# A change to a kernel

A Trainium2 kernel in raw Bass. Each change is traced through the code before it is run; then its result is given, and at the end why.

## The inputs

The reference program's inputs, by name, type and shape:

~~~text
x: float32 [32, 64, 1024]
itok_B_0_15: int32 [32]
itok_B_3_7: int32 [32]
L0_cond_weights: float32 [16, 64, 64]
L0_ffn_weight: float32 [1024, 1024]
L0_ffn_lora_A: float32 [8, 1024, 16]
L0_ffn_lora_B: float32 [8, 16, 1024]
L0_ffn_gw1: float32 [32, 1024]
L0_ffn_gb1: float32 [32]
L0_ffn_ln_gamma: float32 [32]
L0_ffn_ln_beta: float32 [32]
L0_ffn_gw2: float32 [8, 32]
L0_ffn_gb2: float32 [8]
L1_cond_weight: float32 [8, 1024, 1024]
L1_ffn_w_gate: float32 [2752, 1024]
L1_ffn_w_up: float32 [2752, 1024]
L1_ffn_w_down: float32 [1024, 2752]
~~~

## The kernel

This version passes the check below. Parts that the changes do not touch are left out, as marked.

~~~python
from contextlib import ExitStack
import concourse.bass as bass
from concourse import mybir
F32 = mybir.dt.float32
F16 = mybir.dt.float16
I8 = mybir.dt.int8
I32 = mybir.dt.int32
U8 = mybir.dt.uint8
I16 = mybir.dt.int16
ALU = mybir.AluOpType
ACT = mybir.ActivationFunctionType
X = mybir.AxisListType.X
ds = bass.ds
P = 128
NB, SEQ, D = 32, 64, 1024
NTOK = NB * SEQ
NT = NTOK // P
KC = D // P
H = D // 2
E, R, GH = 8, 16, 32
# ... lines 21 to 24 left out
INNER = 2752
IC = (INNER + P - 1) // P
LAST = INNER - (IC - 1) * P
GRP = 512
HALF = GRP // 2
NP = IC // 2
# ... lines 31 to 33 left out
ACT_COLS = (NB + 4) * SEQ
# ... lines 35 to 38 left out
ROUND = 1.5 * 2.0 ** 23 + 15360.0
BITS = 15360.0
LN_EPS = 1e-5
Q_EPS = 1e-5
# ... lines 43 to 50 left out
NPIECE = 24
# ... lines 52 to 58 left out
STEPS = ((1, 0, 0, True), (3, 3, 2, True), (4, 4, 1, True), (5, 5, 3, True),
         (0, 1, 0, False), (6, 2, 2, False), (2, 6, 3, False))
def build_program(nc, x, adapter_id, cond_id, cond_w, w0, lora_a, lora_b, gw1, gb1, ln_g, ln_b, gw2, gb2,
                  w1, w_gate, w_up, w_down, out):
    ctx = ExitStack()
    with ctx:
        def sb(name, shape, dt):
            return ctx.enter_context(nc.sbuf_tensor(name, shape, dt))
        def sem(name):
            return ctx.enter_context(nc.semaphore(name))
        w1s_dram = nc.dram_tensor("w1s_scratch", [NADP, KC, P, 2 * D], F16, kind="Internal").ap()
        x1_dram = nc.dram_tensor("x1_scratch", [NTOK, D], F32, kind="Internal").ap()
        wa_dram = nc.dram_tensor("wa_scratch", [NP, P, 2, 7 * H], F16, kind="Internal").ap()
        wb_dram = nc.dram_tensor("wb_scratch", [7, P, NP, H], F16, kind="Internal").ap()
        act_t = sb("act_t", [P, 2, KC, ACT_COLS], F16)
# ... lines 74 to 109 left out
        wq_gate = [view(region_q, 16, [D], F32), view(region_q, 0, [D], F32)]
        wq_up = [view(region_q, 20, [D], F32), view(region_q, 4, [D], F32)]
        wq_down = [view(region_q, 24, [D], F32), view(region_q, 44, [D], F32)]
        wd = view(region_q, 8, [8, H], F16)
        wa = [view(region_q, 28 + 8 * i, [8, H], F16) for i in range(2)]
        gate_s = [view(region_q, 48, [GRP], F32), view(region_w, 77, [GRP], F32)]
        st = [view(region_q, 50 + 8 * i, [8, HALF], F32) for i in range(2)]
        ring = [view(region_q, 14 * i, [2 * 7 * H], F16) for i in range(2)]
        ring_a = [r.rearrange("p (h o k c) -> p h o k c", h=2, o=7, k=KC // 2) for r in ring]
        ring_b = [r[:, 0:NP * H].rearrange("p (t d) -> p t d", t=NP) for r in ring]
        p1_s, u2_s, c22_s, c12_s, c21_s = [view(region_q, 28 + 2 * i, [GRP], F32) for i in range(5)]
        dp1, du2, du5 = [[view(region_q, 28 + 2 * (3 * i + j), [H], F32) for i in range(2)] for j in range(3)]
        t32 = view(region_q, 40, [4, HALF], F32)
# ... lines 123 to 128 stand in the diff
        g1b = sb("g1b", [P, GH], F32)
        lng = sb("lng", [P, GH], F32)
        lnb = sb("lnb", [P, GH], F32)
        g2w = view(region_q, 64, [E * GH], F32)
        g2b = sb("g2b", [P, E], F32)
        iota_i = sb("iota_i", [P, NB], I32)
        part_i = sb("part_i", [P, 1], I32)
        iota = sb("iota", [P, NB], F32)
        stat_g = sb("stat_g", [P, NPIECE_G], F32)
        stat = sb("stat", [P, NPIECE], F32)
# ... lines 139 to 147 stand in the diff
        ids_row_i = view(region_w, 61.0, [NB], I32)[0:NB]
        ids_col_i = view(region_w, 61.125, [1], I32)[0:NB]
        odd_i = view(region_w, 61.15625, [1], I32)[0:NB]
# ... lines 151 to 163 left out
        pair = [ctx.enter_context(nc.psum_tensor(f"pair{i}", [P, D], F32)) for i in range(4)]
        def q_bank(ic, kind):
            return bank16((6, 7, 6 if isinstance(ic, int) and ic < 2 else 4)[kind])
# ... lines 167 to 221 left out
        stat_step = sem("stat_step")
# ... lines 223 to 230 left out
        wq_loaded = [sem(f"wq_loaded{i}") for i in range(6)]
        clipped = [sem(f"clipped{i}") for i in range(3)]
        rounded = [sem(f"rounded{i}") for i in range(3)]
        rounded_odd = sem("rounded_odd")
        zeroed = sem("zeroed")
        q_turned = [sem(f"q_turned{i}") for i in range(3)]
        q_out = [sem(f"q_out{i}") for i in range(3)]
        wa_step = sem("wa_step")
        wa_ready = sem("wa_ready")
        wa_stored = [sem(f"wa_stored{i}") for i in range(2)]
# ... lines 241 to 243 left out
        gu_done = sem("gu_done")
        gate_scaled = sem("gate_scaled")
        prod_done = sem("prod_done")
        st_step = sem("st_step")
        st_ready = sem("st_ready")
        inter_high = sem("inter_high")
        inter_low = sem("inter_low")
        step_loaded = [sem(f"step_loaded{i}") for i in range(2)]
        step_done = sem("step_done")
        gs_done = sem("gs_done")
        p1_copied = sem("p1_copied")
        u2_done = sem("u2_done")
        c22_step = sem("c22_step")
        c12_done = sem("c12_done")
        c21_done = sem("c21_done")
        inter1_done = sem("inter1_done")
# ... lines 260 to 281 left out
        def wait_if(eng, sem, n):
            if not isinstance(n, int) or n > 0:
                eng.wait_ge(sem, n)
        def at(a, i):
# ... lines 286 to 288 left out
            return a[:, ds(i, 1)].rearrange(f"p x {' '.join(names)} -> p (x {names[0]}) {' '.join(names[1:])}")
        def chunked(a):
            return a.rearrange("p (k c) -> p k c", k=KC)
        def field(eng, at, i, hi, least=0):
            return eng.value_load(ixi[0:1, ds(at + i, 1)], min_val=least, max_val=hi)
        def fields(eng, at, n, hi):
            return nc.values_load_multi_w_load_instructions(ixi[0:1, ds(at, n)], engines=(eng.engine,), min_val=0,
                                                            max_val=hi)[1]
        wd_view = w_down.rearrange("(t p) i -> p t i", p=P)
# ... lines 298 to 306 stand in the diff
            eng.dma_start(wq_down[h].rearrange("p (t i) -> p t i", t=KC)[:, :, 0:cols],
                          wd_view[:, :, ds((p + h * NP - 1) * P + P, cols)]).then_inc(wq_loaded[4 + h], 16)
        def store_wa(eng, p, h, n):
            eng.wait_ge(wa_ready, n + 1)
            eng.dma_start(wa_dram[ds(p, 1), :, h].rearrange("a p n -> (a p) n"),
                          wa[h][:, 1:8, :].rearrange("p a b -> p (a b)")).then_inc(wa_stored[h], 16)
        def store_wb(eng, p):
            eng.wait_ge(wb_ready, p + 1)
            eng.dma_start(wb_dram[:, :, ds(p, 1), :].rearrange("o p a d -> p o (a d)"), wd[:, 0:7, :])\
               .then_inc(wb_stored, 16)
        def bank(s, i):
            return pair[2 * s + i // 2][:, (i % 2) * H:(i % 2 + 1) * H]
# ... lines 319 to 327 left out
        def piece_size(p):
            last = NPIECE // 2 - 1
# ... lines 330 to 336 left out
        def _(sp):
# ... lines 338 to 440 left out
            def load_products(q, o):
                wait_if(sp, step_done, q - 1)
                sp.dma_start(ring_b[(q + 1) % 2], wb_dram[o]).then_inc(step_loaded[(q + 1) % 2], 16)
            def load_unit(q, u, s):
                sp.wait_ge(step_done, q - 1)
                sp.dma_start(ring[s], wa_dram[ds(u, 1)].rearrange("a p h n -> (a p) (h n)"))\
                  .then_inc(step_loaded[s], 16)
            def load_res(g):
                for tt in range(TPG):
                    if tt == 0:
                        sp.wait_ge(inter_low, NP * (g + 1))
# ... lines 452 to 454 left out
            def store_out(g, tt, done, n):
                m = TPG * g + tt
                b0 = field(sp, F_PERM, 2 * m, NB - 1)
                b1 = field(sp, F_PERM, 2 * m + 1, NB - 1)
                sp.wait_ge(done, n)
                sp.dma_start(out_rows[ds(b0 * SEQ, SEQ), :], res[tt][0:SEQ, :]).then_inc(out_stored[tt], 16)
# ... lines 461 to 467 stand in the diff
                q0 = 18 * g
                if g == 0:
# ... lines 470 to 477 stand in the diff
                    load_products(q0 + j, STEPS[j][1])
# ... lines 479 to 485 stand in the diff
                if g < NG - 1:
                    load_unit(q0 + 8, 1, 1)
                for tp in range(2):
                    store_out(g, tp + 2, out21_done, 2 * g + tp + 1)
                if g < NG - 1:
# ... lines 491 to 497 stand in the diff
        @block.gpsimd
        def _(pool):
            pool.iota(iota_i[:, :], pattern=[[1, NB]], base=0, channel_multiplier=0).then_inc(consts_ready, 1)
            pool.iota(part_i[:, :], pattern=[[0, 1]], base=0, channel_multiplier=1).then_inc(consts_ready, 1)
# ... lines 502 to 509 left out
            def load_cond(i, c):
                cond = fields(pool, F_COND + 16 * i + 2 * c, 4, 15)
                for s in range(2):
                    wait_if(pool, cond_loaded[c + s], 32 * i if c > 0 else 0)
                    for h in range(2):
                        pool.dma_start(at(cond_bd[h * SEQ:(h + 1) * SEQ], 8 * i + c + s)[:, h * SEQ:(h + 1) * SEQ],
                                       cond_rows[ds(cond[2 * s + h] * SEQ, SEQ), :]).then_inc(cond_loaded[c + s], 16)
# ... lines 517 to 521 left out
            pool.memset(act_t[:, :, :, NTOK:ACT_COLS], 0.0).then_inc(consts_ready, 1)
# ... lines 523 to 529 left out
            for k in range(NPIECE // 2):
                ahead = field(pool, F_NEXT, k, NADP - 1)
                pool.wait_ge(w1_loaded, ahead * 16 + 16)
                pool.tensor_tensor(tick[:, k:k + 1], ones[0:1, 0:1], ones[0:1, 0:1], ALU.mult)
                if k > 0:
                    pool.wait_ge(z_done, k)
                if k == 1:
                    pool.wait_ge(x1_transposed, NT)
                    pool.wait_ge(acc_released, NT)
                    for s in range(2):
# ... lines 540 to 550 stand in the diff
                    .then_inc(inter_low, 1)
            for g in range(1, NG):
                with pool.Fori(0, NP // 2) as i:
# ... lines 554 to 557 left out
        def _(pe):
            def transpose8(dst, src, idn):
                for k in range(KC):
                    mm = pe.transpose(dst[:, k * P:(k + 1) * P], src[:, k * P:(k + 1) * P], idn[:, :])
# ... lines 562 to 575 left out
            def turn_factors():
                pe.wait_ge(w_low, 6)
                pe.wait_ge(factors_loaded, 32)
                for k in range(KC):
                    mm = pe.transpose(pair[2][:, k * GH:(k + 1) * GH], gw1_nat[0:GH, k * P:(k + 1) * P],
# ... lines 581 to 584 left out
                for r in range(R):
                    mm = pe.transpose(pair[3][:, r * E * KC:(r + 1) * E * KC], lora_spread[:, r * P:(r + 1) * P], by_chunk)
# ... lines 587 to 605 left out
            def mix(t):
# ... lines 607 to 615 left out
                for k in range(KC):
                    mm = pe.matmul(pair[s][:, k * P:(k + 1) * P], mix_nat[slot][:, k * P:(k + 1) * P],
                                   at(cond_bd, t), start=True, stop=True)
                mm.then_inc(y_done, 1)
            def gate(t):
                wait_if(pe, tmp_copied, t - 2)
                dst = gate_bank(t)
                n = 0
                for k in range(KC):
                    for a, b in ((0, 0), (0, 1), (1, 0)):
                        mm = pe.matmul(dst, act_t[:, a, k, ds(t * P, P)], ag[:, b, k, :],
# ... lines 627 to 707 left out
            def linear(k, s, fields=None):
# ... lines 709 to 717 left out
                for c in range(KC):
                    for a, b in ((0, 0), (0, 1), (1, 0)):
                        for h in range(2):
                            mm = pe.matmul(pair[s][:, h * H:(h + 1) * H], act_t[:, a, c, ds(at, P)],
# ... lines 722 to 747 left out
            def turn_q(n, h, p, kinds=(2, 0, 1)):
                for kind in kinds:
                    pe.wait_ge(*((rounded[kind], n + 1) if kind else ((rounded[0], rounded_odd)[h], p + 1)))
                    if isinstance(n, int) and n < 2 and kind == 2:
                        pe.wait_ge(q_out[0], n + 1)
                    elif isinstance(n, int) and 0 < n <= 2 and kind == 0:
                        pe.wait_ge(q_out[2], n)
                    elif not isinstance(n, int) or n > 0:
                        pe.wait_ge(q_out[kind], n)
                    src = halves((wq_gate[h], wq_up[h], wq_down[h])[kind])
                    dst = q_bank(n, kind)
                    for k in range(KC):
                        mm = pe.transpose(dst[:, k * P:(k + 1) * P], src[:, k], ident16[:, :])
                    mm.then_inc(q_turned[kind], 1)
            def gate_part(n, s, dst, first):
# ... lines 763 to 765 left out
                for k in range(KC):
                    for a in range(2):
                        mm = pe.matmul(dst[:, s * H:(s + 1) * H],
# ... lines 769 to 772 left out
            def gate_up(n, s):
                gate_part(n, s, pair[0], 2)
                gate_part(n, s, pair[1], 0).then_inc(gu_done, 1)
# ... lines 776 to 802 left out
            gate_part(0, 0, pair[1], 0).then_inc(gu_done, 1)
            def token_op(g, o, k):
                if o < 3:
                    at_g, quarter = g, (0, 2, 3)[o]
                else:
# ... lines 808 to 818 stand in the diff
                    pe.wait_ge(inter1_done, base - 1)
                for j in range(7):
                    o_a, o_b, b, opens = GATE_STEPS[j]
                    if j == 4:
                        pe.wait_ge(p1_copied, base + 1)
                    if j == 5:
# ... lines 825 to 837 stand in the diff
                    mm.then_inc(gs_done if j < 6 else step_done, 1)
            def down(g):
                for j in range(7):
                    o_a, o_b, b, opens = STEPS[j]
                    q = 18 * g + j
                    r = (q + 1) % 2
                    pe.wait_ge(step_loaded[r], 16 * (q // 2 + 1))
                    for part in ((range(0, NP - 1), range(NP - 1, NP)) if j == 0 else (range(NP),)):
                        for tp in range(2):
                            s_bank = (NP + g + tp) % 2
                            if j == 0 and part[0] == 0 and tp == 0:
# ... lines 849 to 860 stand in the diff
                                pe.wait_ge(dp1_copied, 2 * g + tp + 1)
                            if j == 5:
                                pe.wait_ge(du5_done, 2 * g + tp + 1)
                            if j == 6:
                                pe.wait_ge(out22_done, 2 * g + tp + 1)
                            for p in part:
                                for a in range(2):
                                    mm = pe.matmul(bank(s_bank, b), iop[:, a, p, o_a, tp * P:(tp + 1) * P],
                                                   ring_b[r][:, p], start=(opens and p == 0 and a == 0),
                                                   stop=(not opens or b == 1) and p == NP - 1 and a == 1,
                                                   skip_group_check=True)
                            if part[-1] == NP - 1:
                                mm.then_inc(dn_done if tp == 0 else step_done, 1)
            pe.wait_ge(z_low, NSLOT)
            turn_q(2, 0, 1)
            gate_up(1, 1)
            with loop(pe, 1, NP - 1) as i:
                turn_q(2 * i + 1, 1, i)
# ... lines 879 to 887 stand in the diff
                unit(g, 0, 1)
# ... lines 889 to 895 stand in the diff
            def high(dst, src, scale):
                return act.activation(dst, src, ACT.Copy, scale=scale)
            ps8 = [p[:, :].rearrange("p (k c) -> p k c", k=KC) for p in pair]
# ... lines 899 to 902 left out
            act.activation(ssum[0:1, 3:4], ones[0:1, 0:1], ACT.Copy)
# ... lines 904 to 906 left out
            for t in range(2):
                for h in range(2):
                    act.dma_start(cond_bd[h * SEQ:(h + 1) * SEQ, t, h * SEQ:(h + 1) * SEQ],
                                  cond_rows[ds(cond[2 * t + h] * SEQ, SEQ), :]).then_inc(cond_first[t], 16)
# ... lines 911 to 933 left out
            def load_gate(p):
                cols = piece_cols(p)
# ... lines 936 to 938 left out
            def sum_gate(p):
                cols = piece_cols(p)
# ... lines 941 to 1050 left out
            def high_z(k):
# ... lines 1052 to 1055 left out
                high(act_t[:, 0, :, ds(d1, SEQ)], ps8[2][:, :, SEQ:P], ACT_SCALE).then_inc(z_high, 1)
# ... lines 1057 to 1069 left out
                    for s in range(4):
                        act.wait_ge(w_stored[s], stores(2 * r + 2))
            for s in range(2):
# ... lines 1073 to 1082 stand in the diff
                    act.wait_ge(q_turned[kind], n + 1)
                    src = q_bank(n, kind).bitcast(I16).rearrange("p (a b) -> p a b", a=2)
                    if kind == 0 and (not isinstance(n, int) or n >= 2):
                        act.wait_ge(gu_done, n - 1)
                        act.wait_ge(wa_stored[h], 16 * p)
                    if kind == 2 and h == 0:
                        wait_if(act, wb_stored, 16 * p)
                    if kind < 2:
                        dst = wa[h][:, 2 - 2 * kind:4 - 2 * kind]
# ... lines 1092 to 1097 stand in the diff
                    if not isinstance(m, int) or 1 < m < IC - 2:
# ... lines 1099 to 1105 stand in the diff
            def scale_gate(n, s):
# ... lines 1107 to 1112 stand in the diff
            def copy_p1(g, u, s):
                base = NP * (g - 1) + u
# ... lines 1115 to 1120 stand in the diff
                        act.wait_ge(dn_done, 7 * g + 1)
                    else:
# ... lines 1123 to 1129 stand in the diff
            def high_t(g, k):
                act.wait_ge(t_ready, 4 * g + k + 1)
                act.activation(act_t[:, 0, k::4, g * GRP:(g + 1) * GRP],
                               t32[:, :, :].rearrange("p (q a) c -> p q (a c)", q=2), ACT.Copy).then_inc(t_high, 1)
# ... lines 1134 to 1165 left out
            for m in range(1, 5):
                scale_gate(m - 1, (m - 1) % 2)
                evacuate(m, m % 2, m // 2)
                if m % 2 == 0:
                    high_inter(0, m // 2 - 1, (m // 2 - 1) % 2)
            with act.Fori(1, 4) as i:
                for c in range(1, 5):
                    m = 4 * i + c
                    scale_gate(m - 1, (c - 1) % 2)
                    evacuate(m, c, 2 * i + c // 2)
# ... lines 1176 to 1182 stand in the diff
                    high_inter(0, m // 2 - 1, (m // 2 - 1) % 2)
# ... lines 1184 to 1194 stand in the diff
                down(g)
                if g < NG - 1:
                    for k in range(1, KC // 2):
                        high_t(g, k)
        @block.vector
        def _(v):
            ps8 = [p[:, :].rearrange("p (k c) -> p k c", k=KC) for p in pair]
            def low(dst, src, scale, hi):
# ... lines 1203 to 1427 left out
            def copy_z(k, s):
                v.wait_ge(z_done, k + 1)
                v.tensor_scalar(z_nat[s][:, H:D], pair[s][:, H:D], 1.0 / PROD, None, ALU.mult).then_inc(z_copied_v, 1)
# ... lines 1431 to 1442 left out
            for j in range(NPIECE // 2):
                copy_z(j + 1, (j + 1) % 2)
                low_z(j)
                if j >= 2:
# ... lines 1447 to 1456 stand in the diff
                    v.wait_ge(clipped[0], n + 1)
                    v.tensor_scalar(wq_gate[h], wq_gate[h], inv[:, 0:1], ROUND, ALU.mult, ALU.add)\
                     .then_inc(rounded[0], 1)
            def turn_b(p):
                v.wait_ge(q_out[2], 2 * p + 2)
# ... lines 1462 to 1467 left out
            def low_inter(u, s):
                v.wait_ge(inter_high, u + 1)
                v.tensor_tensor(at(iop[:, 1], u), st[s][:, 0:7], at(iop[:, 0], u), ALU.subtract).then_inc(inter_low, 1)
            def turn_a(n, h):
                t = wa[h]
                v.wait_ge(q_out[0], n + 1)
                v.wait_ge(q_out[1], n + 1)
# ... lines 1475 to 1480 left out
            def inter_sums(s, steps):
                t = st[s]
                v.tensor_tensor(t[:, 3], t[:, 7], t[:, 2], ALU.add).then_inc(st_step, 1)
                v.tensor_tensor(t[:, 5], t[:, 1], t[:, 7], ALU.subtract).then_inc(st_step, 1)
                v.wait_ge(st_step, steps + 2)
                v.tensor_tensor(t[:, 4], t[:, 3], t[:, 1], ALU.subtract).then_inc(st_step, 1)
                v.wait_ge(st_step, steps + 3)
                v.tensor_tensor(t[:, 6], t[:, 0], t[:, 4], ALU.subtract).then_inc(st_ready, 1)
            def product(n, h, p, s):
                v.wait_ge(gate_scaled, n + 1)
                if h == 0:
                    wait_if(v, inter_low, p - 1)
                dst = st[s][:, 1:8:6] if h == 0 else st[s][:, 0:3:2]
                v.tensor_tensor(dst, pair[1][:, h * H:(h + 1) * H].rearrange("p (a b) -> p a b", a=2),
                                gate_s[h].rearrange("p (a b) -> p a b", a=2), ALU.mult).then_inc(prod_done, 1)
# ... lines 1496 to 1501 stand in the diff
                a, b, c, d = [bank((s + g) % 2, j) for j in range(4)]
                steps = 3 * NP + 4 * base
                v.wait_ge(gs_done, 6 * base + 3)
                v.wait_ge(p1_copied, base + 1)
                v.tensor_tensor(u2_s, b, p1_s, ALU.add).then_inc(u2_done, 1)
                v.wait_ge(u2_done, base + 1)
                v.tensor_tensor(c22_s, c, u2_s, ALU.add).then_inc(c22_step, 1)
                v.wait_ge(gs_done, 6 * base + 4)
                v.wait_ge(c22_step, 2 * base + 1)
                v.tensor_tensor(c22_s, d, c22_s, ALU.add).then_inc(c22_step, 1)
                v.wait_ge(gs_done, 6 * base + 6)
                v.tensor_tensor(c12_s, c, u2_s, ALU.add).then_inc(c12_done, 1)
                if isinstance(i, int) and i == 0:
                    for tt in (2 * s, 2 * s + 1):
                        v.wait_ge(out_stored[tt], 32 * g)
                else:
                    v.wait_ge(inter_low, NP * g + u - 1)
                v.wait_ge(c12_done, base + 1)
                v.wait_ge(c22_step, 2 * base + 2)
                v.scalar_tensor_tensor(out=st[s][:, 2:8:5], in0=c12_s.rearrange("p (a b) -> p a b", a=2),
                                       scalar=inter_c[:, 0:1], in1=c22_s.rearrange("p (a b) -> p a b", a=2),
                                       op0=ALU.mult, op1=ALU.mult).then_inc(st_step, 1)
                v.wait_ge(step_done, 18 * g - 10 + u)
                v.tensor_tensor(c21_s, d, u2_s, ALU.add).then_inc(c21_done, 1)
                v.wait_ge(c21_done, base + 1)
                v.scalar_tensor_tensor(out=st[s][:, 0:2], in0=a.rearrange("p (a b) -> p a b", a=2),
                                       scalar=inter_c[:, 0:1], in1=c21_s.rearrange("p (a b) -> p a b", a=2),
                                       op0=ALU.mult, op1=ALU.mult).then_inc(inter1_done, 1)
                v.wait_ge(st_step, steps + 1)
                v.wait_ge(inter1_done, base + 1)
                inter_sums(s, steps + 1)
            def turn_t(g, k):
                n = 4 * g + k
                wait_if(v, t_high, n)
                cols = slice((g + 1) * GRP, (g + 2) * GRP)
# ... lines 1537 to 1547 left out
                v.tensor_tensor(act_t[:, 1, k::4, own], t32[:, :, :].rearrange("p (q a) c -> p q (a c)", q=2),
                                act_t[:, 0, k::4, own], ALU.subtract).then_inc(t_low, 1)
            def down(g):
                def wait_product(j, tp):
                    if tp == 0:
                        v.wait_ge(dn_done, 7 * g + j + 1)
                    else:
                        v.wait_ge(step_done, 18 * g + j + 1)
                def onto(dst, src):
                    return v.scalar_tensor_tensor(out=dst, in0=src, scalar=out_c[:, 0:1], in1=dst,
                                                  op0=ALU.mult, op1=ALU.add)
                if g < NG - 1:
# ... lines 1560 to 1566 stand in the diff
                        turn_t(g, k)
                banks = [[bank((NP + g + tp) % 2, j) for j in range(4)] for tp in range(2)]
                for tp in range(2):
# ... lines 1570 to 1578 left out
                    onto(res[tp][:, H:D], du2[tp]).then_inc(dmix_done, 1)
                    onto(res[tp + 2][:, 0:H], du2[tp]).then_inc(dmix_done, 1)
                    v.wait_ge(du5_done, n + 1)
                    onto(res[tp + 2][:, H:D], du5[tp]).then_inc(dmix_done, 1)
# ... lines 1583 to 1586 left out
                for tp in range(2):
                    wait_product(4, tp)
                    onto(res[tp][:, 0:H], banks[tp][0]).then_inc(out11_done, 1)
                for tp in range(2):
                    wait_product(5, tp)
                    onto(res[tp][:, H:D], banks[tp][2]).then_inc(out12_done, 1)
                for tp in range(2):
                    wait_product(6, tp)
                    onto(res[tp + 2][:, 0:H], banks[tp][3]).then_inc(out21_done, 1)
# ... lines 1596 to 1602 left out
            v.tensor_reduce(ssum[:, 1:3], stat[:, :].rearrange("p (a b) -> p a b", a=2), X, ALU.add)\
                .then_inc(stat_summed, 1)
            copy_z(k - 3, 0)
# ... lines 1606 to 1618 stand in the diff
            low_z(k - 4)
            pairs = field(v, F_CUM, NADP - 1, NSLOT)
            quantize(1, 1, 0)
# ... lines 1622 to 1630 left out
            with v.If(pairs > k):
                with v.Fori(k, NSLOT) as i:
                    with v.If(pairs > i):
                        copy_z(i, 1)
                        low_z(i)
            for j in range(k, NSLOT):
# ... lines 1637 to 1642 stand in the diff
                    quantize(m + 2, m % 2, m // 2 + 1)
                if m == 3:
                    low_inter(0, 0)
# ... lines 1646 to 1648 left out
            with v.Fori(1, 4) as i:
                for c in range(4):
                    m = 4 * i + c
                    product(m - 1, (c - 1) % 2, 2 * i + (c - 1) // 2, (c - 1) // 2 % 2)
                    quantize(m + 2, c % 2, 2 * i + c // 2 + 1)
                    if c % 2 == 1:
                        low_inter(2 * i + (c - 3) // 2, (c - 3) // 2 % 2)
                    if c % 2 == 0:
# ... lines 1657 to 1670 stand in the diff
            for g in range(1, NG):
                unit(g, 0, 0)
                unit(g, 0, 1)
# ... lines 1674 to 1680 stand in the diff
        'L1_cond_weight', 'L1_ffn_w_gate', 'L1_ffn_w_up', 'L1_ffn_w_down']
def kernel(**inputs):
    import numpy as _np
# ... lines 1684 to 1696 left out
~~~

## The check

Each version is built for the chip and then run in the instruction-level simulator with its race detector on. The run must end, and the outputs must be finite and agree with the reference within bounds. A version can fail by a data race, a semaphore race, a deadlock, NaN or inf, wrong values, a read of memory that it has not written, or a refusal by the build. The simulator fills memory that was never written with NaN and refuses most reads of bytes that still belong to an earlier tile. The race detector takes semaphore waits and drains, with what follows from them, as order. Queue order serves between TensorE's matmuls and transposes, except in the row-tile case below; on another engine it does not order a compute instruction's write after an earlier compute instruction's read, whatever the distance. It also counts as data races, when nothing orders them, two engines on one PSUM bank and 32-partition quadrant, reads included; two matmuls from different row tiles of one tiling mode into one bank and quadrant; and two Pool instructions in which different Q7 cores both read or both write the same 16 partitions, the cores being counted from each operand's start partition. A wait on an engine's compute instruction covers its earlier compute instructions. Most reads of SBUF or PSUM bytes last written under another tensor's name are refused, padding included.

## Change 1, to the kernel above

~~~diff
--- before.py
+++ after.py
@@ -123,6 +123,7 @@
         z32 = view(region_q, 44, [2, GRP], F32)
         res = [view(region_q, 50 + 4 * i, [D], F32) for i in range(TPG)]
         iop = view(region_w, 0, [2, NP, 7, HALF], F16)
+        w_both = act_t[:, 0, :, NTOK:NTOK + P]
         ident = sb("ident", [P, P], F32)
         ident16 = sb("ident16", [P, P], F16)
         ones = sb("ones", [P, P], F32)
@@ -139,9 +140,9 @@
         tick = sb("tick", [1, NPIECE // 2], F32)
         ssum = sb("ssum", [P, 4], F32)
         mean = sb("mean", [P, 4], F32)
-        clip = sb("clip", [P, 3], F32)
-        nclip = sb("nclip", [P, 3], F32)
-        inv = sb("inv", [P, 3], F32)
+        scales = sb("scales", [P, 3, 4], F32)
+        clip, nclip, inv = [scales[:, i, 0:3] for i in range(3)]
+        clip_both, nclip_both, inv_both = [scales[:, i, 3:4] for i in range(3)]
         inter_c = sb("inter_c", [P, 1], F32)
         out_c = sb("out_c", [P, 1], F32)
         ixi = sb("ixi", [1, NFIELD], I32)
@@ -298,9 +299,14 @@
         def load_q(eng, p, h, n, last=False):
             rows, cols = ((IC - 1) * P, LAST) if last else ((p + h * NP) * P, P)
             for kind, src in enumerate((w_gate, w_up)):
+                if last:
+                    eng.wait_ge(q_turned[0], n - 1)
+                    eng.dma_start(wq_gate[h][(LAST, 0)[kind]:(P, LAST)[kind], :], src[rows:rows + LAST, :])\
+                       .then_inc(wq_loaded[h], 16)
+                    continue
                 if not isinstance(p, int) or n >= 2:
                     eng.wait_ge(q_turned[kind], n - 1)
-                eng.dma_start((wq_gate, wq_up)[kind][h][0:cols, :], src[ds(rows, cols), :])\
+                eng.dma_start((wq_gate, wq_up)[kind][h], src[ds(rows, cols), :])\
                    .then_inc(wq_loaded[2 * kind + h], 16)
             if not isinstance(p, int) or n >= 2:
                 eng.wait_ge(q_turned[2], n - 1)
@@ -461,7 +467,7 @@
                 sp.dma_start(out_rows[ds(b1 * SEQ, SEQ), :], res[tt][SEQ:P, :]).then_inc(out_stored[tt], 16)
             sp.wait_ge(wb_stored, 16 * NP)
             for kind in range(3):
-                sp.wait_ge(q_turned[kind], IC)
+                sp.wait_ge(q_turned[kind], IC - kind % 2)
             for s in range(2):
                 sp.wait_ge(x1_stored[s], 16 * NT // 2)
             for g in range(NG):
@@ -470,8 +476,7 @@
                     load_products(0, STEPS[0][1])
                 load_products(q0 + 1, STEPS[1][1])
                 if g == 0:
-                    for h in range(2):
-                        store_wa(sp, NP - 1, h, IC - 2 + h)
+                    store_wa(sp, NP - 1, 0, IC - 2)
                 load_products(q0 + 2, STEPS[2][1])
                 load_res(g)
                 for j in range(3, 7):
@@ -479,7 +484,7 @@
                 if g < NG - 1:
                     if g == 0:
                         for h in range(2):
-                            sp.wait_ge(wa_stored[h], 16 * NP)
+                            sp.wait_ge(wa_stored[h], 16 * (NP - h))
                     load_unit(q0 + 7, 0, 0)
                 for tp in range(2):
                     store_out(g, tp, out12_done, 2 * g + tp + 1)
@@ -491,7 +496,8 @@
                     with sp.Fori(1, NP // 2) as i:
                         for s in range(2):
                             load_unit(q0 + 7 + 2 * i + s, 2 * i + s, s)
-                    load_unit(q0 + 7 + NP - 1, NP - 1, 0)
+                    sp.wait_ge(step_done, q0 + 7 + NP - 2)
+                    sp.dma_start(ring[0][:, 0:7 * H], wa_dram[NP - 1, :, 0]).then_inc(step_loaded[0], 16)
                     load_products(q0 + 18, STEPS[0][1])
             for tt in range(TPG):
                 sp.wait_ge(out_stored[tt], 32 * NG)
@@ -540,11 +546,8 @@
                         pool.wait_ge(x1_stored[s], 16 * NT // 2)
                 for p in (2 * k, 2 * k + 1):
                     load_piece(p)
-            for kind in range(3):
-                tile = (wq_gate[1], wq_up[1], wq_down[1])[kind]
-                pool.wait_ge(q_turned[kind], IC - 2)
-                wait_if(pool, zeroed, kind)
-                pool.memset(chunked(tile)[:, :, LAST:P] if kind == 2 else tile[LAST:P, :], 0.0).then_inc(zeroed, 1)
+            pool.wait_ge(q_turned[2], IC - 2)
+            pool.memset(chunked(wq_down[1])[:, :, LAST:P], 0.0).then_inc(zeroed, 1)
             def low_inter(g, u, s):
                 pool.wait_ge(inter_high, g * NP + u + 1)
                 pool.tensor_tensor(at(iop[:, 1], u), st[s][:, 0:7], at(iop[:, 0], u), ALU.subtract)\
@@ -808,11 +811,25 @@
                     at_g, quarter = g - 1, o - 3
                 c = at_g * GRP + quarter % 2 * HALF
                 return [act_t[:, a, quarter // 2 * 4 + k, c:c + HALF] for a in range(2)]
-            def unit(g, i, s):
+            def last_part(g, s_bank):
+                for h in range(2):
+                    for k in range(KC):
+                        for a in range(2):
+                            mm = pe.matmul(bank(s_bank, h)[:, 0:HALF], w_both[:, k],
+                                           act_t[:, a, k, g * GRP + h * HALF:g * GRP + (h + 1) * HALF],
+                                           start=(k == 0 and a == 0), stop=(k == KC - 1 and a == 1),
+                                           skip_group_check=True)
+                mm.then_inc(gu_done, 1)
+            def unit(g, i, s, alone=False):
                 base = NP * (g - 1) + 2 * i + s
                 s_bank = (s + g) % 2
+                if alone:
+                    pe.wait_ge(inter1_done, base - 1)
+                    last_part(g, s_bank)
                 pe.wait_ge(step_loaded[s], 16 * i + 16 * (9 * g - 5 + s))
-                if isinstance(i, int) and i == 0:
+                if alone:
+                    pass
+                elif isinstance(i, int) and i == 0:
                     pe.wait_ge(t_low, 4 * g)
                     pe.wait_ge(out21_done, 2 * g - 1 + s)
                 else:
@@ -825,13 +842,13 @@
                         pe.wait_ge(c22_step, 2 * base + 1)
                     if j == 6:
                         pe.wait_ge(c22_step, 2 * base + 2)
-                    for h in (1, 0):
+                    for h in ((0,) if alone else (1, 0)):
                         for k in range(KC // 2):
                             moving = token_op(g, o_b, k)
                             for a in range(2):
                                 mm = pe.matmul(bank(s_bank, b)[:, (1 - h) * HALF:(2 - h) * HALF],
                                                ring_a[s][:, h, o_a, k], moving[a],
-                                               start=(opens and h == 1 and k == 0 and a == 0),
+                                               start=(opens and (h == 1 or alone and b > 1) and k == 0 and a == 0),
                                                stop=((not opens or b == 1) and h == 0 and k == KC // 2 - 1
                                                      and a == 1),
                                                skip_group_check=True)
@@ -849,12 +866,13 @@
                                 pe.wait_ge(inter_low, NP * g + NP - 1)
                                 if g == 0:
                                     for kind in range(3):
-                                        pe.wait_ge(q_out[kind], IC)
+                                        pe.wait_ge(q_out[kind], IC - kind % 2)
                             if j == 0 and part[0] == 0 and tp == 1:
                                 if g == 0:
                                     pe.wait_ge(prod_done, IC)
                                 else:
                                     pe.wait_ge(inter1_done, NP * g)
+                                    pe.wait_ge(prod_done, IC + g)
                             if j == 0 and part[0] > 0 and tp == 0:
                                 pe.wait_ge(inter_low, NP * g + NP)
                             if j == 4:
@@ -879,9 +897,15 @@
                 gate_up(2 * i, 0)
                 turn_q(2 * i + 2, 0, i + 1)
                 gate_up(2 * i + 1, 1)
-            turn_q(IC - 1, 1, NP - 1)
+            turn_q(IC - 1, 1, NP - 1, (2, 0))
             gate_up(IC - 2, 0)
-            gate_up(IC - 1, 1)
+            pe.wait_ge(q_out[0], IC)
+            pe.wait_ge(prod_done, IC - 2)
+            for k in range(KC):
+                for a in range(2):
+                    mm = pe.matmul(pair[0][:, H:D], w_both[:, k], act_t[:, a, k, 0:GRP],
+                                   start=(k == 0 and a == 0), stop=(k == KC - 1 and a == 1))
+            mm.then_inc(gu_done, 1)
             down(0)
             for g in range(1, NG):
                 unit(g, 0, 0)
@@ -889,7 +913,7 @@
                 with loop(pe, 1, NP // 2) as i:
                     unit(g, i, 0)
                     unit(g, i, 1)
-                unit(g, NP // 2, 0)
+                unit(g, NP // 2, 0, alone=True)
                 down(g)
         @block.scalar
         def _(act):
@@ -1073,10 +1097,12 @@
                 act.wait_ge(x1_stored[s], 16 * NT // 2)
             load_q(act, 0, 0, 0)
             def round_q(n, h, p):
-                for kind in ((1, 2), (1, 2, 0))[h]:
+                last = isinstance(n, int) and n == IC - 1
+                for kind in (2, 0) if last else ((1, 2), (1, 2, 0))[h]:
                     act.wait_ge(clipped[kind], n + 1)
                     tile = (wq_gate[h], wq_up[h], wq_down[h])[kind]
-                    act.activation(tile, tile, ACT.Copy, bias=ROUND, scale=inv[:, kind:kind + 1])\
+                    scale = inv_both if last and kind == 0 else inv[:, kind:kind + 1]
+                    act.activation(tile, tile, ACT.Copy, bias=ROUND, scale=scale)\
                        .then_inc(rounded[kind] if kind else rounded_odd, 1)
             def store_q(n, h, p, kinds=(2, 0, 1)):
                 for kind in kinds:
@@ -1092,6 +1118,11 @@
                     else:
                         dst = wd[:, 0:8:7] if h == 0 else wd[:, 1:3]
                     act.activation(dst, src, ACT.Copy, bias=-BITS).then_inc(q_out[kind], 1)
+            def store_last():
+                store_q(IC - 1, 1, NP - 1, (2,))
+                act.wait_ge(q_turned[0], IC)
+                act.activation(w_both, q_bank(IC - 1, 0).bitcast(I16).rearrange("p (k c) -> p k c", k=KC),
+                               ACT.Copy, bias=-BITS).then_inc(q_out[0], 1)
             def evacuate(m, c, p):
                 if c % 2 == 1:
                     store_q(m + 1, 0, p + 1, (0, 1))
@@ -1099,7 +1130,9 @@
                         round_q(m + 2, 1, p + 1)
                     store_q(m + 1, 0, p + 1, (2,))
                 else:
-                    if not isinstance(m, int) or m < IC - 1:
+                    if isinstance(m, int) and m == IC - 2:
+                        store_last()
+                    elif not isinstance(m, int) or m < IC - 1:
                         store_q(m + 1, 1, p)
                     if not isinstance(m, int) or m < IC - 2:
                         round_q(m + 2, 0, p + 1)
@@ -1107,6 +1140,10 @@
                 act.wait_ge(gu_done, n + 1)
                 wait_if(act, prod_done, n - 1)
                 act.activation(gate_s[s], pair[0][:, s * H:(s + 1) * H], ACT.Copy, scale=inter_c[:, 0:1])                   .then_inc(gate_scaled, 1)
+            def scale_last(g, dst, src):
+                act.wait_ge(gu_done, IC + g)
+                act.wait_ge(prod_done, IC + g - 2 if g == 0 else IC + g - 1)
+                act.activation(dst, src, ACT.Copy, scale=inter_c[0:LAST, 0:1]).then_inc(gate_scaled, 1)
             def high_inter(g, u, s):
                 act.wait_ge(st_ready, g * NP + u + 1)
                 act.activation(at(iop[:, 0], u), st[s][:, 0:7], ACT.Copy).then_inc(inter_high, 1)
@@ -1115,6 +1152,13 @@
                 act.wait_ge(gs_done, 6 * base + 1)
                 wait_if(act, u2_done, base)
                 act.activation(p1_s, bank((s + g) % 2, 0), ACT.Copy).then_inc(p1_copied, 1)
+            def last_p1(g):
+                base = NP * g - 1
+                scale_last(g, gate_s[1][0:LAST].rearrange("p (a b) -> p a b", a=2),
+                           pair[2 * (g % 2)][LAST:P, :].rearrange("p (a b) -> p a b", a=2)[:, :, 0:HALF])
+                act.wait_ge(gs_done, 6 * base + 1)
+                act.wait_ge(u2_done, base)
+                act.activation(p1_s[:, HALF:GRP], bank(g % 2, 0)[:, HALF:GRP], ACT.Copy).then_inc(p1_copied, 1)
             def down(g):
                 for tp in range(2):
                     if tp == 0:
@@ -1123,7 +1167,7 @@
                         act.wait_ge(step_done, 18 * g + 1)
                     if g == 0 and tp == 0:
                         for h in range(2):
-                            act.wait_ge(wa_stored[h], 16 * NP)
+                            act.wait_ge(wa_stored[h], 16 * (NP - h))
                     if g > 0:
                         act.wait_ge(inter1_done, NP * g)
                     act.activation(dp1[tp], bank((NP + g + tp) % 2, 0), ACT.Copy).then_inc(dp1_copied, 1)
@@ -1176,7 +1220,10 @@
                     if c % 2 == 0:
                         high_inter(0, 2 * i + c // 2 - 1, (c // 2 - 1) % 2)
             for m in range(17, IC + 1):
-                scale_gate(m - 1, (m - 1) % 2)
+                if m < IC:
+                    scale_gate(m - 1, (m - 1) % 2)
+                else:
+                    scale_last(0, gate_s[1][0:LAST], pair[0][LAST:P, H:D])
                 if m < IC - 1:
                     evacuate(m, m % 2, m // 2)
                 if m % 2 == 0:
@@ -1184,11 +1231,15 @@
             for g in range(NG):
                 if g > 0:
                     copy_p1(g, 0, 0)
-                    with act.Fori(0, NP // 2) as i:
+                    with act.Fori(0, NP // 2 - 1) as i:
                         copy_p1(g, 2 * i + 1, 1)
                         high_inter(g, 2 * i, 0)
                         copy_p1(g, 2 * i + 2, 0)
                         high_inter(g, 2 * i + 1, 1)
+                    copy_p1(g, NP - 2, 1)
+                    high_inter(g, NP - 3, 0)
+                    last_p1(g)
+                    high_inter(g, NP - 2, 1)
                     high_inter(g, NP - 1, 0)
                 if g < NG - 1:
                     high_t(g, 0)
@@ -1447,10 +1498,14 @@
                     for p in (2 * j - 4, 2 * j - 3):
                         sum_piece(p)
             def quantize(n, h, p, last=False):
-                for kind in range(3):
+                if last:
+                    v.wait_ge(stat_step, 8)
+                    v.wait_ge(wq_loaded[h], 16 * p + 32)
+                    v.tensor_scalar(wq_gate[h], wq_gate[h], clip_both, nclip_both, ALU.min, ALU.max)\
+                     .then_inc(clipped[0], 1)
+                    v.wait_ge(zeroed, 1)
+                for kind in (2,) if last else range(3):
                     tile = (wq_gate[h], wq_up[h], wq_down[h])[kind]
-                    if last:
-                        v.wait_ge(zeroed, kind + 1)
                     v.wait_ge(wq_loaded[2 * kind + h], 16 * p + 16)
                     v.tensor_scalar(tile, tile, clip[:, kind:kind + 1], nclip[:, kind:kind + 1], ALU.min, ALU.max)                     .then_inc(clipped[kind], 1)
                 if h == 0:
@@ -1496,6 +1551,43 @@
                 if h == 1:
                     v.wait_ge(prod_done, n + 1)
                     inter_sums(s, 3 * p)
+            def product_last(g, up, gate, dst):
+                v.memset(st[0][LAST:P, 0:3:2], 0.0).then_inc(stat_step, 1)
+                v.wait_ge(gate_scaled, IC + g)
+                v.tensor_tensor(dst, up, gate, ALU.mult).then_inc(prod_done, 1)
+            def last_unit(g):
+                u = NP - 1
+                base = NP * g - 1
+                a, b, c, d = [bank(g % 2, j)[:, HALF:GRP] for j in range(4)]
+                u2, c22, c12, c21, p1 = [t[:, HALF:GRP] for t in (u2_s, c22_s, c12_s, c21_s, p1_s)]
+                steps = 3 * NP + 4 * base
+                v.wait_ge(inter_low, NP * g + u - 1)
+                product_last(g, pair[2 * (g % 2)][0:LAST, :].rearrange("p (a b) -> p a b", a=2)[:, :, 0:HALF],
+                             gate_s[1][0:LAST].rearrange("p (a b) -> p a b", a=2), st[0][0:LAST, 0:3:2])
+                v.wait_ge(gs_done, 6 * base + 3)
+                v.wait_ge(p1_copied, base + 1)
+                v.tensor_tensor(u2, b, p1, ALU.add).then_inc(u2_done, 1)
+                v.wait_ge(u2_done, base + 1)
+                v.tensor_tensor(c22, c, u2, ALU.add).then_inc(c22_step, 1)
+                v.wait_ge(gs_done, 6 * base + 4)
+                v.wait_ge(c22_step, 2 * base + 1)
+                v.tensor_tensor(c22, d, c22, ALU.add).then_inc(c22_step, 1)
+                v.wait_ge(gs_done, 6 * base + 6)
+                v.tensor_tensor(c12, c, u2, ALU.add).then_inc(c12_done, 1)
+                v.wait_ge(c12_done, base + 1)
+                v.wait_ge(c22_step, 2 * base + 2)
+                v.scalar_tensor_tensor(out=st[0][:, 7], in0=c12, scalar=inter_c[:, 0:1], in1=c22,
+                                       op0=ALU.mult, op1=ALU.mult).then_inc(st_step, 1)
+                v.wait_ge(step_done, 18 * g - 10 + u)
+                v.tensor_tensor(c21, d, u2, ALU.add).then_inc(c21_done, 1)
+                v.wait_ge(c21_done, base + 1)
+                v.scalar_tensor_tensor(out=st[0][:, 1], in0=a, scalar=inter_c[:, 0:1], in1=c21,
+                                       op0=ALU.mult, op1=ALU.mult).then_inc(inter1_done, 1)
+                v.wait_ge(st_step, steps + 1)
+                v.wait_ge(inter1_done, base + 1)
+                v.wait_ge(stat_step, 9 + g)
+                v.wait_ge(prod_done, IC + g)
+                inter_sums(0, steps + 1)
             def unit(g, i, s):
                 u = 2 * i + s
                 base = NP * (g - 1) + u
@@ -1560,7 +1652,7 @@
                     if g == 0:
                         v.wait_ge(gu_done, IC)
                         for h in range(2):
-                            v.wait_ge(wa_stored[h], 16 * NP)
+                            v.wait_ge(wa_stored[h], 16 * (NP - h))
                     else:
                         v.wait_ge(step_done, 18 * g)
                     for k in range(KC // 2):
@@ -1606,13 +1698,13 @@
             v.wait_ge(mean_done, 1)
             v.tensor_scalar(mean[:, 0:3], pair[3][:, 0:3], 1.0 / (INNER * D), None, ALU.mult).then_inc(stat_step, 1)
             v.wait_ge(stat_step, 1)
-            v.tensor_scalar(clip[:, :], mean[:, 0:3], Q_EPS, None, ALU.add).then_inc(stat_step, 1)
+            v.tensor_scalar(clip, mean[:, 0:3], Q_EPS, None, ALU.add).then_inc(stat_step, 1)
             v.tensor_scalar(out_c[:, :], mean[:, 2:3], 1.0 / INTER_SCALE, None, ALU.mult).then_inc(stat_step, 1)
             v.scalar_tensor_tensor(out=inter_c[:, :], in0=mean[:, 0:1], scalar=INTER_SCALE / ACT_SCALE ** 2,
                                    in1=mean[:, 1:2], op0=ALU.mult, op1=ALU.mult).then_inc(stat_step, 1)
             v.wait_ge(stat_step, 4)
-            v.tensor_scalar(nclip[:, :], clip[:, :], -1.0, None, ALU.mult).then_inc(stat_step, 1)
-            v.reciprocal(inv[:, :], clip[:, :]).then_inc(stat_step, 1)
+            v.tensor_scalar(nclip, clip, -1.0, None, ALU.mult).then_inc(stat_step, 1)
+            v.reciprocal(inv, clip).then_inc(stat_step, 1)
             v.wait_ge(stat_step, 6)
             v.tensor_copy(mean[:, 3:4], mean[:, 2:3]).then_inc(scales_ready, 1)
             quantize(0, 0, 0)
@@ -1637,6 +1729,8 @@
                 with v.If(pairs <= j):
                     v.tensor_copy(cnt[0:1, 0, j - k:j - k + 1], out_c[0:1, :]).then_inc(z_low, 1)
             quantize(3, 1, 1)
+            v.tensor_copy(scales[0:LAST, :, 3], scales[0:LAST, :, 1]).then_inc(stat_step, 1)
+            v.tensor_copy(scales[LAST:P, :, 3], scales[LAST:P, :, 0]).then_inc(stat_step, 1)
             for m in range(1, 4):
                 product(m - 1, (m - 1) % 2, (m - 1) // 2, (m - 1) // 2 % 2)
                 if m > 1:
@@ -1657,14 +1751,21 @@
                         turn_b(2 * i + c // 2)
                     turn_a(m + 1, (c + 1) % 2)
             for m in range(16, IC + 1):
-                product(m - 1, (m - 1) % 2, (m - 1) // 2, (m - 1) // 2 % 2)
+                if m < IC:
+                    product(m - 1, (m - 1) % 2, (m - 1) // 2, (m - 1) // 2 % 2)
+                else:
+                    product_last(0, pair[0][0:LAST, H:D].rearrange("p (a b) -> p a b", a=2),
+                                 gate_s[1][0:LAST].rearrange("p (a b) -> p a b", a=2), st[0][0:LAST, 0:3:2])
+                    v.wait_ge(stat_step, 9)
+                    v.wait_ge(prod_done, IC)
+                    inter_sums(0, 3 * (NP - 1))
                 if m < IC - 2:
                     quantize(m + 2, m % 2, m // 2 + 1, last=(m == IC - 3))
                 if m % 2 == 1:
                     low_inter((m - 3) // 2, (m - 3) // 2 % 2)
                 if m < IC and m % 2 == 0:
                     turn_b(m // 2)
-                if m < IC - 1:
+                if m < IC - 2:
                     turn_a(m + 1, (m + 1) % 2)
             low_inter(NP - 1, (NP - 1) % 2)
             down(0)
@@ -1674,7 +1775,7 @@
                 with v.Fori(1, NP // 2) as i:
                     unit(g, i, 0)
                     unit(g, i, 1)
-                unit(g, NP // 2, 0)
+                last_unit(g)
                 down(g)
 _INS = ['x', 'itok_B_3_7', 'itok_B_0_15', 'L0_cond_weights', 'L0_ffn_weight', 'L0_ffn_lora_A', 'L0_ffn_lora_B',
         'L0_ffn_gw1', 'L0_ffn_gb1', 'L0_ffn_ln_gamma', 'L0_ffn_ln_beta', 'L0_ffn_gw2', 'L0_ffn_gb2',
~~~

### Trace

1. The hunks in order.
- `w_both` is a view of `act_t[:, 0, :, 2048:2176]`.
- `scales` [P,3,4] replaces `clip`, `nclip` and `inv`; column 3 is the mixed scale.
- `load_q(last)` puts gate rows on partitions 64:128 and up rows on 0:64 of `wq_gate[1]`, both on `wq_loaded[1]`.
- SP: `q_turned[1]` target 21; one fewer `store_wa`; `wa_stored[1]` target 160; unit 10 loads half a ring slot.
- Pool: only `wq_down[1]` is zeroed.
- PE: `last_part`, `unit(alone)`, new waits in `down`, a merged matmul for n=21 into `pair[0][:, H:D]`.
- ACT: `round_q`, `store_last`, `scale_last`, `last_p1`.
- Vector: `quantize(last)`, `product_last`, `last_unit`, `scales` copies on `stat_step`, no last `turn_a`.

Constants: IC=22, LAST=64, NP=11, GRP=512, HALF=256.

2. Does the merged load count correctly? `wq_loaded[1]` holds 160 after p=0..9, and two DMAs add 32. `v.wait_ge(wq_loaded[h], 16 * p + 32)` asks 192, the full total, so no partial count can satisfy it. The overwrite waits `q_turned[0]` at 20, which covers n=19, the previous user of `wq_gate[1]`. Rows 0:64 and 64:128 together fill all 128 partitions, so dropping the gate and up memsets leaves nothing unwritten. Closed.

3. Who writes column 3 of `scales`? Up occupies partitions 0:64, and `scales[0:LAST, :, 3]` is copied from column 1; gate occupies 64:128 and copies column 0. Both follow `v.wait_ge(stat_step, 6)`. They raise the count to 8, which `v.wait_ge(stat_step, 8)` requires before the clip. ACT reads `inv_both` after `clipped[0]` reaches 22. The mapping and the order both hold.

4. Do the semaphores that lose increments agree? At n=21, `clipped` and `rounded` advance for kind 2, `clipped[0]` goes to 22 and `rounded_odd` to 11, which are what `round_q` and `turn_q(..., (2, 0))` ask. Kind 1 stops at 21, and both consumers use `IC - kind % 2`. `store_wa(sp, NP - 1, 0, IC - 2)` asks `wa_ready` 21, reached by `turn_a(20)`, since `m < IC - 2` ends at m=19. `wa_stored` ends at 176 and 160, matching `16 * (NP - h)`. These counts match.

5. Is `w_both` safe as padding? It is written on ACT after `q_turned[0]` reaches 22, which PE issues after `pe.wait_ge(z_low, NSLOT)`, so the work on adapter slots that used those columns has finished. `turn_t` and `high_t` stop at column 2048. PE waits `q_out[0]` at 22 before reading. The chunk order `(k c)` is that of the transposes. It closes with the `z_low` wait.

6. Group 0, final trip. PE waits `prod_done` 20, so `pair[0][:, H:D]` from n=19 has been consumed. The merged matmul raises `gu_done` to 22. ACT copies gate rows 64:128 to `gate_s[1][0:64]` after `prod_done` 20, giving `gate_scaled` 22. Vector memsets `st[0][64:128, 0:3:2]`, reaching `stat_step` 9, and multiplies, reaching `prod_done` 22. The memset follows `wait_if(v, inter_low, p - 1)` at 9 from `product(20)`, so `st[0]`'s unit-8 readers are done. `down(0)` writes that pair only after `pe.wait_ge(prod_done, IC)`. Meanwhile `gate_up(20, 0)` uses the other half, another bank. No conflict appears in group 0.

7. Are the operands legal there? ACT reads PSUM partitions 64:128 and writes SBUF partitions 0:64, with a scale from partitions 0:64. The Trainium skill does not say that starts of an input and an output must match. Each product has one PSUM input. No refusal is established.

8. Group 1, the lone unit. `unit(1, 5, 0, alone=True)`: base = 10, `s_bank` = (0+1)%2 = 1, so banks 0 and 1 of it are the two halves of `pair[2]`. PE waits `inter1_done` 9, so unit 8's reads of this bank set are complete. `last_part` then writes columns 0:256 of bank 0 and of bank 1 with `start`, and the last matmul raises `gu_done` to 23.

Accumulation: steps opening banks 0 and 1 do not set `start`, as only `b > 1` does with `alone`. The Trainium skill's PSUM page says `first_mm` clears the bits of the whole bank, and a later matmul without it overwrites where bits are clear; columns 256:512 thus begin correctly. Arithmetic closes.

9. When may the consumers of `last_part` read? `last_p1(1)` calls `scale_last`, which waits `act.wait_ge(gu_done, IC + g)` = 23 and `prod_done` 22, then reads `pair[2][64:128]`, columns 0:256 of both banks. Only afterwards does it wait `gs_done` 61 and copy P1. Vector's `product_last` then waits `gate_scaled` 23 and reads partitions 0:64 of the same two banks.

What does PE do meanwhile? After `last_part` it executes `pe.wait_ge(step_loaded[s], ...)`, then `if alone: pass`, then step j=0. The visible waits inside the loop are at j=4 (`p1_copied`), j=5 and j=6 (`c22_step`). None sits before j=0. `step_loaded[0]` comes from SP, whose wait is on `step_done` for unit 9, and says nothing about ACT's read.

10. Which bank does j=0 write? `GATE_STEPS` is left out, but `copy_p1` and `last_p1` take P1 from `bank(..., 0)` after `gs_done` 6*base+1, the first step's increment. So step 0 writes bank 0: `bank(1, 0)[:, 256:512]`, on all 128 partitions.

Thus, after `gu_done` 23, PE writes bank 0 of `pair[2]` while ACT reads bank 0, quadrants 2 and 3, at columns 0:256. The columns are disjoint, but the bank and quadrants are the same. The Trainium skill's PSUM page says a different address in the same bank and quadrant still collides and raises `PSUM_COLLISION`. The check counts it as a data race.

11. Can some other chain order them? ACT's read would have to finish before j=0, needing PE to wait on `gate_scaled`, `prod_done` or something after them. `prod_done` IC+g is waited only in `down(g)`; `p1_copied` only at j=4. The reverse order, read after j=0, fails too: `scale_last` waits nothing in `gs_done`. Neither direction has an edge. Vector's later read of partitions 0:64 likewise has no edge to step 0, nor to the step that opens bank 1.

12. Remaining places. `last_unit` waits for `p1_copied`, `c22_step`, `inter1_done`, `stat_step` 9+g and `prod_done` IC+g before `inter_sums`, and those counts match. `high_t` and `turn_t` overwrite act group g only past `step_done` 18g, after `last_part`. Nothing deadlocks: `u2_done` base is already given by unit 9.

13. Weighing. Build, group 0 and the counts show no fault. The unordered PE write and ACT read on bank 0 of the lone unit's bank set exists on every schedule, from group 1 onward, and is met before any wrong value could be compared. The forecast is a data race, by PSUM bank conflict.

Verdict before the run: it fails with a data race (chance of passing: 5 in 100).

### Result

The version failed with a data race.

~~~text
PsumBankConflict: PSUM bank conflict (core 0): Activation READ(pair2) and the earlier PE WRITE(pair2) both use PSUM bank 4, partitions 64-95, and nothing orders them: the earlier instruction is PE instruction #5252 and engine Activation is only synchronized with PE instructions through #5244.
Prior Instruction I-9266 :  PE Matmult out=[dt.float32@pair2_set+256:[[1024, 128], [1, 256]]] in=[dt.float16@act_t_set+25856:[[36864, 128], [1, 256]], dt.float16@region_q_set+896:[[33792, 128], [1, 128]]] start_tensor_calc=False stop_tensor_calc=False tile_size=(128, 128) tile_position=(0, 0)  update:S[gs_done]++1
Current Instruction I-13294 : ACT Activation wait:S[prod_done]>=22 out=[dt.float32@region_w_set+19712:[[20480, 64], [1, 512]]] in=[dt.float32@pair2_set+65536:[[1024, 64], [512, 2], [1, 256]], 0, dt.float32@inter_c_set:[[1, 64], [1, 1]], 0] func=ActivationFunctionType.Copy  update:S[gate_scaled]++1
~~~

## Trying a fix

Steps 9 to 11 found this. In `unit(1, 5, 0, alone=True)` PE #5244 ends `last_part`; #5252, eight matmuls later, ends step 0 in `pair2` columns 256:512, bank 4. The Activation READ of partitions 64-95 is `scale_last` in `last_p1(1)`. Step 0 needs a wait for both readers.

~~~diff
--- before.py
+++ after.py
@@ -827,4 +827,5 @@
                     pe.wait_ge(inter1_done, base - 1)
                     last_part(g, s_bank)
+                    pe.wait_ge(prod_done, IC + g)
                 pe.wait_ge(step_loaded[s], 16 * i + 16 * (9 * g - 5 + s))
                 if alone:
~~~

`prod_done` reaches `IC + g` only after Vector's product, which itself waits for ACT's `gate_scaled`, so one wait covers both readers before any step writes banks 0 and 1. Neither reader needs this unit's `gs_done`: they need `gu_done`, `inter_low` through unit 8 and earlier products, all available, so no deadlock should arise. What remains is a fault in groups 1 to 3 that the first message hid, or a left-out line that disturbs the later groups. Chance of passing: 85 in 100.

The patched version passed the check.

The pass confirms that the wait closes the reported race and that nothing behind it fails the check in groups 1 to 3; the patched version was not run on a chip. It cures the fault, since `prod_done` follows both readers of both banks. It gives up the overlap of those reads with the lone unit's first steps. The same wait in `down(g)` for g > 0 is now implied and harmless.

## Why change 1 failed

The deciding rule is the check's, and the PSUM page that step 10 cites has it too: two engines on one bank and quadrant collide, even at disjoint columns. Before the change the lone unit's banks held only the products of its own steps, and `copy_p1` read bank 0 after the first step's `gs_done`, while PE held the fifth step, j=4, behind `p1_copied`. That pair of waits does not cover a reader placed ahead of step 0.

A chip would be harmed when the accesses overlap: the page reports `PSUM_COLLISION`, status 1004, as measured, with colliding readers mostly getting wrong data (this kernel on a chip: not run).

The trace in hindsight. The forecast was right. Steps 9 to 11 decided it.

Step 9 is false in one detail: "SP, whose wait is on `step_done` for unit 9". For group 1's load q0 is 0, so `q0 + 7 + NP - 2` is 16; `down(0)` gives 7 and each unit one, so 16 is unit 8, the previous user of ring slot 0. The conclusion does not depend on it.

Step 10 inferred step 0's bank because `GATE_STEPS` is left out; the message confirms it. Step 11's remark on the step opening bank 1 also rests on that table, and its Vector read is untested by the message; the patched version orders both. The build doubt of step 7 is settled for the check, since the patched version passed with both forms of `scale_last`, reading partitions `LAST:P` and writing `0:LAST`.

To carry over. When a PSUM bank is shared by a new product and an existing accumulation sequence, check that the matmul engine waits for the new product's readers before its next write to any column of that bank in the 32-partition quadrants that they read.
